# A change to a kernel

A Trainium2 kernel in raw Bass. Each change is traced through the code before it is run; then its result is given, and at the end why.

## The inputs

From the reference program:

~~~python
kernel_name = 'mk_seq_postln_d1_jaxref_r8_1f2560'
_drawn_inputs = setup_inputs
def setup_inputs(seed: int=0):
    np.random.seed(seed)
    _w = jnp.asarray
    def _L0_attn_setup():
        import jax, jax.numpy as jnp
        import numpy as np
        import math
        NUM_HEADS = 16
        key = jax.random.key(seed)
        ks = jax.random.split(key, 5)
        B, S, D = (2, 256, 256)
        scale = 1.0 / math.sqrt(D)
        return {'x': jax.random.normal(ks[0], (B, S, D), dtype=jnp.float32), 'Wq': jax.random.normal(ks[1], (D, D), dtype=jnp.float32) * scale, 'Wk': jax.random.normal(ks[2], (D, D), dtype=jnp.float32) * scale, 'Wv': jax.random.normal(ks[3], (D, D), dtype=jnp.float32) * scale, 'Wp': jax.random.normal(ks[4], (D, D), dtype=jnp.float32) * scale}
    _L0_attn_in = _L0_attn_setup()
    def _L0_ffn_setup():
        import jax, jax.numpy as jnp
        import numpy as np
        H, I, E, K = (256, 96, 8, 2)
        NUM_LOADED = 8
        key = jax.random.key(seed)
        ks = jax.random.split(key, 5)
        scale = 0.02
        return {'hidden_states': jax.random.normal(ks[0], (2, 128, H), dtype=jnp.float32), 'router_w': jax.random.normal(ks[1], (E, H), dtype=jnp.float32) * scale, 'gate_w': jax.random.normal(ks[2], (E, I, H), dtype=jnp.float32) * scale, 'up_w': jax.random.normal(ks[3], (E, I, H), dtype=jnp.float32) * scale, 'down_w': jax.random.normal(ks[4], (E, H, I), dtype=jnp.float32) * scale}
    _L0_ffn_in = _L0_ffn_setup()
    _d = {'L0_attn_x': _L0_attn_in['x'], 'L0_attn_Wq': _L0_attn_in['Wq'], 'L0_attn_Wk': _L0_attn_in['Wk'], 'L0_attn_Wv': _L0_attn_in['Wv'], 'L0_attn_Wp': _L0_attn_in['Wp'], 'L0_ffn_router_w': _L0_ffn_in['router_w'], 'L0_ffn_gate_w': _L0_ffn_in['gate_w'], 'L0_ffn_up_w': _L0_ffn_in['up_w'], 'L0_ffn_down_w': _L0_ffn_in['down_w']}
    _x0 = _d['L0_attn_x']
    _d['L0_attn_x'] = jax.random.normal(jax.random.fold_in(jax.random.key(seed), 1), (2, 512, 256), dtype=_x0.dtype)
    del _x0
    return _d
def setup_inputs(seed=0):
    import zlib
    import numpy as np
    out = dict(_drawn_inputs(seed))
    spreads = {}
    factors = {'L0_ffn_router_w': 8.0,
     'L0_ffn_gate_w': 7.777,
     'L0_ffn_up_w': 7.713,
     'L0_ffn_down_w': 7.692}
    for name, (base, spread) in spreads.items():
        noise = np.random.default_rng([zlib.crc32(name.encode()), seed]).standard_normal(out[name].shape)
        drawn = base * np.exp(spread * noise) if base else spread * noise
        out[name] = jnp.asarray(drawn.astype(out[name].dtype))
    for name, factor in factors.items():
        out[name] = (out[name] * factor).astype(out[name].dtype)
    return out
~~~

## The kernel

This version passes the check below. Parts that the changes do not touch are left out, as marked.

~~~python
from contextlib import ExitStack
import concourse.bass as bass
from concourse import mybir
F32 = mybir.dt.float32
F32R = mybir.dt.float32r
BF16 = mybir.dt.bfloat16
U32 = mybir.dt.uint32
ALU = mybir.AluOpType
ACT = mybir.ActivationFunctionType
AX = mybir.AxisListType
P = 128
B, S, D = 2, 512, 256
H, HD = 16, 16
KC = D // P
NT = S // P
QH = 4
NQ = H // QH
G = B * NQ
E, I = 8, 96
EI = E * I
FC = EI // P
EPS = 1e-5
SCALE = HD ** -0.5
MASKED = -1e30
STACK = 4 * HD
MAXROW = 96
SLOTS = 3
SEG = [0, 512, 896, 1152]
PTW = 1280
VW = 32
UNITS1 = [(3, [h]) for h in range(4)] + [(2, [h]) for h in range(4)] + [(1, [0, 1]), (1, [2, 3]), (0, [0, 1, 2, 3])]
UNITS2 = [(3 - t, hs) for t, hs in UNITS1]
NU = len(UNITS1)
CONSTS = 7 + 2 * SLOTS
CONSTS_ALL = CONSTS + E + 7
MASK_AFTER = [4, 8, 10, 11]
LEAD = NU + 5
def chain(b):
    return [("OTR", b, 0), ("OTR", b, 1), ("Y", b, 0), ("Y", b, 1), ("LN1", b, 0), ("XT", b, 0), ("XT", b, 1),
            ("RL", b, 0), ("RT", b, 0), ("RC", b, 0)]
def make_plan():
    plan = [("PROJ", 0, n) for n in range(4)] + [("V", 0, n) for n in range(4)]
    second = [("PROJ", 1, n) for n in range(4)] + [("V", 1, n) for n in range(4)]
    links = []
    for s in range(G * NU + LEAD):
        if s < G * NU:
            plan.append(("S1", s // NU, s % NU))
        if s >= 2 and second:
            plan.append(second.pop(0))
        if s >= NU and s % NU == 0 and s <= G * NU:
            plan.append(("NM", s // NU - 1, 0))
        if s >= LEAD:
            g, u = divmod(s - LEAD, NU)
            plan.append(("S2", g, u))
            if g >= 1 and u in (2, 4, 6, 8):
                plan.append(("PV", g - 1, u // 2 - 1))
            if g >= 1 and u == 9:
                plan.append(("OC", g - 1, 0))
            if g >= 1 and u == 10:
                plan.append(("OT", g - 1, 0))
                if g == NQ:
                    links = chain(0)
            if links and u % 2 and u < 10:
                plan.append(links.pop(0))
            if g in (1, 2, 3) and u in (1, 3, 5, 7):
                plan.append(("GH", 0, 4 * (g - 1) + u // 2))
    plan += links
    links = chain(1)
    plan += [("PV", G - 1, j) for j in range(NT)] + [("OC", G - 1, 0), ("GU", 0, 0), ("OT", G - 1, 0)]
    n_links = {1: 2, 2: 3, 3: 0, 4: 3, 5: 1, 6: 0, 7: 1}
    for n in range(1, B * FC + 3):
        if n < B * FC:
            plan.append(("GU", n // FC, n % FC))
        for _ in range(n_links.get(n, 0)):
            plan.append(links.pop(0))
        if n - 1 < B * FC:
            plan.append(("CB", (n - 1) // FC, (n - 1) % FC))
        if 0 <= n - 2 < B * FC:
            plan.append(("DN", (n - 2) // FC, (n - 2) % FC))
            if (n - 2) % FC == FC - 1:
                plan.append(("LN2", (n - 2) // FC, 0))
    assert not links
    return plan
PLAN = make_plan()
MISC = {s: n for n, s in enumerate([s for s in PLAN if s[0] in ("OT", "OTR", "Y", "XT", "RL", "RT", "RC")])}
PROJ_BANK = {s: n for n, s in enumerate([s for s in PLAN if s[0] in ("PROJ", "V")])}
def layer_kernel(nc, xT_d, x_d, wqkv_d, wp_d, wr_d, wgu_d, wd_d, out_d):
    with ExitStack() as ctx:
        def sb(name, shape, dt=F32):
            return ctx.enter_context(nc.sbuf_tensor(name, shape, dt))
        def sem(name):
            return ctx.enter_context(nc.semaphore(name))
# ... lines 93 to 95 left out
        gu_raw = early[:, 0:KC * 2 * EI].rearrange("p (k n) -> p k n", k=KC)
        wp = sb("wp", [P, KC, D])
        wd_raw = sb("wd_raw", [P, FC, D])
# ... lines 99 to 102 left out
        gu_hi = qk[0][:, 0:3].rearrange("p a k n -> p (a k n)").rearrange("p (k n) -> p k n", k=KC)
        gu_lo = qk[1][:, 0:3].rearrange("p a k n -> p (a k n)").rearrange("p (k n) -> p k n", k=KC)
# ... lines 105 to 107 left out
        h_hl = flat[0][:, 0:3 * 2 * S].rearrange("p (r a n) -> p r a n", r=3, a=2)
        wd_hl = flat[2][:, 0:2 * FC * D].rearrange("p (a c n) -> p a c n", a=2, c=FC)
        pt = sb("pt", [P, 2, QH, PTW])
        temps = pt[:, 0].rearrange("p h n -> p (h n)")
        silu_g = temps[:, 0:2 * S].rearrange("p (r n) -> p r n", r=2)
        gated = temps[:, 2 * S:4 * S].rearrange("p (r n) -> p r n", r=2)
        hidden = temps[:, 4 * S:6 * S].rearrange("p (r n) -> p r n", r=2)
        ot = sb("ot", [P, 2, S])
        attn = sb("attn", [P, NT, D])
        attnT = sb("attnT", [P, KC, S])
        x1T = sb("x1T", [P, 2, B, KC, S], F32R)
        mx = sb("mx", [P, 2, NT, QH])
        nm = [sb("nm_hi", [QH, S], F32R), sb("nm_lo", [QH, S], F32R)]
        rden = sb("rden", [P, 2, NT, QH])
        stats = sb("stats", [P, 2 * B * NT, 6])
        mv = sb("mv", [P, 2 * B * NT, 2])
        std = sb("std", [P, 2 * B * NT])
        rstd = sb("rstd", [P, 2 * B * NT])
        lgT = sb("lgT", [2 * E, S])
        lg2 = sb("lg2", [P, NT, E])
# ... lines 128 to 138 left out
        ident = sb("ident", [P, P])
        identb = sb("identb", [P, P], BF16)
        maskb = sb("maskb", [P, P], BF16)
        spread = attnT[0:2 * E].rearrange("p k n -> p (k n)")[:, 0:EI]
        spread_r = sb("spread_r", [2 * E, EI], F32R)
        iota_e = sb("iota_e", [P, E])
        eps = sb("eps", [P, 1])
        bank = [ctx.enter_context(nc.psum_tensor(f"bank{n}", [P, 512], F32)) for n in range(8)]
        s1_bank, s2_bank, pv_bank, nm_bank, misc = bank[0:3], bank[3:5], bank[5], bank[6], bank[7]
        proj_bank = bank[3:7]
        ffn_bank, coef_bank, y_bank = bank[0:3], bank[6], bank[3:5]
        def gate_bank(n):
            return ffn_bank[2 * n % 3]
        def up_bank(n):
            return ffn_bank[(2 * n + 1) % 3]
        ld_xT = [sem(f"ld_xT{b}") for b in range(B)]
        ld_wp, ld_x, ld_wr, ld_gu, ld_wd = (sem(n) for n in ("ld_wp", "ld_x", "ld_wr", "ld_gu", "ld_wd"))
        ld_w = [sem(f"ld_w{n}") for n in "qkv"]
        consts = sem("consts")
        pool_own = sem("pool_own")
# ... lines 159 to 165 left out
        nm_t = sem("nm_t")
        nm_hi = sem("nm_hi_done")
        nm_lo = sem("nm_lo_done")
# ... lines 169 to 172 left out
        pv = sem("pv")
        ot_copied = sem("ot_copied")
        m_full = sem("m_full")
        m_read = sem("m_read")
        dve_own = sem("dve_own")
        attn_done = sem("attn_done")
        attnT_done = sem("attnT_done")
        stat_done = sem("stat_done")
        std_done = sem("std_done")
        ln_done = sem("ln_done")
        x1T_hi = sem("x1T_hi")
        x1T_done = sem("x1T_done")
# ... lines 185 to 189 left out
        gu_hi_done = sem("gu_hi_done")
        gu_split = sem("gu_split")
        wd_split = sem("wd_split")
# ... lines 193 to 197 left out
        hid = sem("hid")
        hid_hi = sem("hid_hi")
        hid_lo = sem("hid_lo")
        down = sem("down")
        y_read = sem("y_read")
        stored = sem("stored")
        block = ctx.enter_context(nc.Block())
        @block.sync
        def _(sp):
            sp.dma_start(xT[:, :, 0:S], xT_d[:, :, 0:S]).then_inc(ld_xT[0], 16)
            sp.dma_start(wqkv[:, 0], wqkv_d[:, 0]).then_inc(ld_w[0], 16)
            sp.dma_start(wqkv[:, 2], wqkv_d[:, 2]).then_inc(ld_w[2], 16)
            def fill(g):
                b, c, r = g // NQ, g % NQ // 2, 64 * (g % 2)
                sp.wait_ge(qk_lo, 4 * b + 2 * c + 2)
                sp.wait_ge(qk_hi, 4 * b + 2 * c + 2)
                if g >= SLOTS:
                    sp.wait_ge(s2, NU * (g - SLOTS + 1))
                for side, parts in ((0, (0, 1, 0, 1)), (1, (2, 2, 3, 3))):
                    for n, part in enumerate(parts):
                        sp.dma_start(stacks[HD * n:HD * n + HD, g % SLOTS, side, :, :].bitcast(F32),
                                     qk[b][r:r + 64, part, c, :].bitcast(F32)).then_inc(filled[g % SLOTS], 16)
            fill(0)
            sp.dma_start(xT[:, :, S:2 * S], xT_d[:, :, S:2 * S]).then_inc(ld_xT[1], 16)
            fill(1)
            fill(2)
            sp.dma_start(x[:, :, :], x_d).then_inc(ld_x, 16)
            sp.dma_start(wp[:, :, :], wp_d).then_inc(ld_wp, 16)
            sp.dma_start(wr_raw[:, :, :], wr_d).then_inc(ld_wr, 16)
            sp.dma_start(wd_raw[:, :, :], wd_d).then_inc(ld_wd, 16)
            for step, g, u in PLAN:
                if step == "NM":
                    sp.wait_ge(nm_hi, g + 1)
                    sp.wait_ge(nm_lo, g + 1)
                    for n in range(2):
                        sp.dma_start(stacks[MAXROW + n:MAXROW + n + 1, g % SLOTS, 1, :, :].bitcast(F32),
                                     nm[n][:, :].bitcast(F32)).then_inc(nm_in, 16)
                    if g == 0:
                        sp.wait_ge(proj, len(PROJ_BANK))
                        sp.dma_start(gu_raw, wgu_d).then_inc(ld_gu, 16)
                if step == "S2" and u == NU - 1 and g + SLOTS < G:
                    fill(g + SLOTS)
                if step == "LN2":
                    sp.wait_ge(ln_done, 2 + g + 1)
                    sp.dma_start(out_d[:, g * NT:(g + 1) * NT, :], x[:, g * NT:(g + 1) * NT, :]).then_inc(stored, 16)
            sp.wait_ge(stored, 16 * B)
        @block.gpsimd
        def _(pool):
            made = 0
            def make(ins):
                nonlocal made
                made += 1
                ins.then_inc(consts, 1)
                pool.wait_ge(consts, made)
            make(nc.gpsimd.memset(ident[:, :], 0.0))
            make(nc.gpsimd.affine_select(out=ident[:, :], in_=ident[:, :], compare_op=ALU.not_equal, fill=1.0, base=0,
# ... lines 254 to 261 left out
            make(nc.gpsimd.memset(vv[:, :, :, HD:HD + 1], 1.0))
            make(nc.gpsimd.memset(vv[:, :, :, HD + 1:VW], 0.0))
            assert made == CONSTS
            make(nc.gpsimd.memset(eps[:, :], EPS))
            for e in range(E):
                make(nc.gpsimd.memset(iota_e[:, e:e + 1], float(e)))
            make(nc.gpsimd.memset(spread[:, :], 0.0))
# ... lines 269 to 272 left out
            make(nc.gpsimd.tensor_copy(spread_r[:, :], spread[:, :]))
            pool.wait_ge(ld_wr, 16)
            make(nc.gpsimd.tensor_copy(wr[:, :, 0:E], wr_raw[:, :, :]))
            make(nc.gpsimd.tensor_tensor(wr[:, :, E:2 * E], wr_raw[:, :, :], wr[:, :, 0:E].bitcast(F32), ALU.subtract))
            assert made == CONSTS_ALL
            own = 0
            pieces = [(k, slice(n * 256, n * 256 + 256)) for k in range(KC) for n in range(6)]
            for step, g, u in PLAN:
                if step == "S2" and u + 1 in MASK_AFTER:
                    j = MASK_AFTER.index(u + 1)
                    pool.wait_ge(exp_done, NU * g + u + 1)
                    v = pt[:, g % 2, :, SEG[j]:SEG[j] + P]
                    nc.gpsimd.affine_select(out=v, in_=v, compare_op=ALU.is_ge, fill=0.0, base=0,
                                            pattern=[[0, QH], [1, P]], channel_multiplier=-1).then_inc(masked, 1)
                    if g == 5 and j == 0:
                        for n in range(SLOTS):
                            pool.wait_ge(filled[n], 128 * ((G - 1 - n) // SLOTS + 1))
                    if g >= 5:
                        for k, cols in pieces[4 * (g - 5) + j:4 * (g - 5) + j + 1]:
                            n = 4 * (g - 5) + j
                            pool.wait_ge(gu_hi_done, n + 1)
                            nc.gpsimd.tensor_tensor(gu_lo[:, k, cols], gu_raw[:, k, cols], gu_hi[:, k, cols].bitcast(F32),
                                                    ALU.subtract).then_inc(gu_split, 1)
                    if g >= 6 and j >= 1:
                        c = 3 * (g - 6) + j - 1
                        if c == 0:
                            pool.wait_ge(ld_wd, 16)
                        nc.gpsimd.tensor_copy(wd_hl[:, 0, c, :], wd_raw[:, c, :]).then_inc(pool_own, 1)
                        own += 1
                        pool.wait_ge(pool_own, own)
                        nc.gpsimd.tensor_tensor(wd_hl[:, 1, c, :], wd_raw[:, c, :], wd_hl[:, 0, c, :].bitcast(F32),
                                                ALU.subtract).then_inc(wd_split, 1)
                if step == "CB":
                    n = FC * g + u
                    pool.wait_ge(hid_hi, n + 1)
                    if n >= 3:
                        pool.wait_ge(down, n - 2)
                    nc.gpsimd.tensor_tensor(h_hl[:, n % 3, 1, :], hidden[:, n % 2, :], h_hl[:, n % 3, 0, :].bitcast(F32),
                                            ALU.subtract).then_inc(hid_lo, 1)
        @block.scalar
        def _(act):
            act.dma_start(wqkv[:, 1], wqkv_d[:, 1]).then_inc(ld_w[1], 16)
            for step, g, u in PLAN:
                if step == "PROJ":
                    act.wait_ge(proj, PROJ_BANK[step, g, u] + 1)
                    nc.scalar.copy(qk[g][:, 2 * (u % 2), u // 2, :], proj_bank[PROJ_BANK[step, g, u] % 4][:, :]).then_inc(qk_hi, 1)
                elif step == "V":
                    act.wait_ge(proj, PROJ_BANK[step, g, u] + 1)
                    nc.scalar.copy(vv[:, g * NT + u, :, 0:HD],
                                   proj_bank[PROJ_BANK[step, g, u] % 4][:, 0:D].rearrange("p (h d) -> p h d", h=H)).then_inc(v_done, 1)
                elif step == "GH":
                    if u == 0:
                        act.wait_ge(ld_gu, 16)
                        act.wait_ge(filled[0], 256)
                        act.wait_ge(filled[1], 128)
                        act.wait_ge(filled[2], 128)
                    k, cols = u // 6, slice(u % 6 * 256, u % 6 * 256 + 256)
                    nc.scalar.copy(gu_hi[:, k, cols], gu_raw[:, k, cols]).then_inc(gu_hi_done, 1)
                elif step == "NM":
                    act.wait_ge(nm_t, g + 1)
                    if g >= 1:
                        act.wait_ge(nm_in, 32 * g)
                    nc.scalar.mul(nm[0][:, :], nm_bank[0:QH, :], -1.0).then_inc(nm_hi, 1)
                elif step == "S2":
                    j, heads = UNITS2[u]
                    w = S - P * j
                    n = NU * g + u
                    act.wait_ge(s2, n + 1)
                    if g >= 2 and u == 0:
                        act.wait_ge(pv, NT * (g - 1))
                    nc.scalar.activation(pt[:, g % 2, heads[0]:heads[-1] + 1, SEG[j]:SEG[j] + w],
                                         s2_bank[n % 2][:, 0:w * len(heads)].rearrange("p (h n) -> p h n", h=len(heads)),
                                         ACT.Exp, scale=SCALE).then_inc(exp_done, 1)
                elif step == "OC":
                    act.wait_ge(pv, NT * (g + 1))
                    if g >= 2:
                        act.wait_ge(m_full, MISC["OT", g - 2, 0] + 1)
                    nc.scalar.copy(ot[:, g % 2, :], pv_bank[:, :]).then_inc(ot_copied, 1)
                elif step == "OTR":
                    act.wait_ge(m_full, MISC[step, g, u] + 1)
                    if g == 0 and u == 0:
                        act.wait_ge(consts, CONSTS_ALL)
                    nc.scalar.copy(attnT[:, u, :], misc[:, :]).then_inc(m_read, 1)
                elif step == "LN1":
                    act.wait_ge(stat_done, NT * (g + 1))
                    act.wait_ge(consts, CONSTS_ALL)
                    nc.scalar.activation(std[:, NT * g:NT * g + NT], mv[:, NT * g:NT * g + NT, 1], ACT.Sqrt,
                                         bias=eps[:, :]).then_inc(std_done, 1)
                elif step == "LN2":
                    n = NT * (B + g)
                    act.wait_ge(stat_done, n + NT)
                    nc.scalar.activation(std[:, n:n + NT], mv[:, n:n + NT, 1], ACT.Sqrt, bias=eps[:, :]).then_inc(std_done, 1)
                elif step == "XT":
                    act.wait_ge(m_full, MISC[step, g, u] + 1)
                    nc.scalar.copy(x1T[:, 0, g, u, :], misc[:, :]).then_inc(x1T_hi, 1)
                elif step == "RL":
                    act.wait_ge(m_full, MISC[step, g, u] + 1)
                    nc.scalar.copy(lgT[:, :], misc[0:2 * E, :]).then_inc(m_read, 1)
                elif step == "RT":
                    act.wait_ge(gap_done, g + 1)
                    nc.scalar.activation(th[:, :], gap[:, :], ACT.Tanh, scale=0.5).then_inc(th_done, 1)
                elif step == "GU":
                    n = FC * g + u
                    act.wait_ge(gate, n + 1)
                    if n == 0:
                        act.wait_ge(pv, NT * G)
                    if n >= 2:
                        act.wait_ge(gated_done, n - 1)
                    nc.scalar.activation(silu_g[:, n % 2, :], gate_bank(n)[:, :], ACT.Silu).then_inc(silu_done, 1)
                    if n == B * FC - 1:
                        nc.scalar.preload_act_table(ACT.Sqrt)
                elif step == "CB":
                    n = FC * g + u
                    act.wait_ge(hid, n + 1)
                    if n >= 3:
                        act.wait_ge(down, n - 2)
                    nc.scalar.copy(h_hl[:, n % 3, 0, :], hidden[:, n % 2, :]).then_inc(hid_hi, 1)
        @block.vector
        def _(dve):
            own = 0
            def then(ins):
                nonlocal own
                own += 1
                ins.then_inc(dve_own, 1)
                dve.wait_ge(dve_own, own)
            def norm_stats(n):
                then(nc.vector.bn_stats(stats[:, n, :], x[:, n % (B * NT), :]))
                nc.vector.bn_aggr(mv[:, n, :], stats[:, n, :]).then_inc(stat_done, 1)
            def norm_apply(first, count):
                dve.wait_ge(std_done, first // NT + 1)
                then(nc.vector.reciprocal(rstd[:, first:first + NT], std[:, first:first + NT]))
                for n in range(first, first + NT):
                    t = n % (B * NT)
                    last = nc.vector.tensor_scalar(x[:, t, :], x[:, t, :], mv[:, n, 0:1], rstd[:, n:n + 1],
                                                   ALU.subtract, ALU.mult)
                last.then_inc(ln_done, 1)
            for step, g, u in PLAN:
                if step == "PROJ":
# ... lines 411 to 413 left out
                    nc.vector.tensor_tensor(qk[g][:, side + 1, u // 2, :], proj_bank[n % 4][:, :],
                                            qk[g][:, side, u // 2, :].bitcast(F32), ALU.subtract).then_inc(qk_lo, 1)
                elif step == "S1":
                    t, heads = UNITS1[u]
                    w = P * (t + 1)
                    n = NU * g + u
                    dve.wait_ge(s1, n + 1)
                    nc.vector.tensor_reduce(mx[:, g % 2, t, heads[0]:heads[-1] + 1],
                                            s1_bank[n % 3][:, 0:w * len(heads)].rearrange("p (h n) -> p h n", h=len(heads)),
                                            AX.X, ALU.max).then_inc(s1_read, 1)
                elif step == "NM":
                    dve.wait_ge(nm_hi, g + 1)
                    nc.vector.scalar_tensor_tensor(out=nm[1][:, :], in0=nm_bank[0:QH, :], scalar=-1.0,
                                                   in1=nm[0][:, :].bitcast(F32), op0=ALU.mult,
                                                   op1=ALU.subtract).then_inc(nm_lo, 1)
                elif step == "OT":
                    m = misc[:, :].rearrange("p (t h c) -> p t h c", t=NT, h=QH)
# ... lines 431 to 433 left out
                    then(nc.vector.reciprocal(rden[:, g % 2], m[:, :, :, HD]))
                    q = g % NQ
                    o = attn[:, :, q * 64:q * 64 + 64].rearrange("p t (h d) -> p t h d", h=QH)
                    for t in range(NT):
                        last = nc.vector.tensor_tensor(o[:, t], m[:, t, :, 0:HD],
                                                       rden[:, g % 2, t, :].unsqueeze(2).to_broadcast([P, QH, HD]), ALU.mult)
                        if t < NT - 1:
                            continue
                        last.then_inc(attn_done, 1)
                    dve.wait_ge(attn_done, g + 1)
                    nc.vector.engine_nop().then_inc(m_read, 1) if False else dve.sem_inc(m_read, 1)
                elif step == "Y":
                    dve.wait_ge(m_full, MISC[step, g, u] + 1)
                    if g == 0 and u == 0:
                        dve.wait_ge(ld_x, 16)
                    t = g * NT + 2 * u
                    own_x = x[:, t:t + 2, :].rearrange("p t n -> p (t n)")
                    nc.vector.tensor_tensor(own_x, misc[:, :], own_x, ALU.add).then_inc(m_read, 1)
                    dve.wait_ge(m_read, MISC[step, g, u] + 1)
                    norm_stats(t)
                    norm_stats(t + 1)
                elif step == "LN1":
                    norm_apply(NT * g, NT)
                elif step == "LN2":
                    dve.wait_ge(down, FC * (g + 1))
                    for u2 in range(2):
                        t = g * NT + 2 * u2
                        own_x = x[:, t:t + 2, :].rearrange("p t n -> p (t n)")
                        nc.vector.tensor_tensor(own_x, y_bank[u2][:, :], own_x, ALU.add).then_inc(y_read, 1)
                        dve.wait_ge(y_read, 2 * g + u2 + 1)
                        norm_stats(B * NT + t)
                        norm_stats(B * NT + t + 1)
                    norm_apply(NT * (B + g), NT)
                elif step == "XT":
                    dve.wait_ge(x1T_hi, KC * g + u + 1)
                    nc.vector.tensor_tensor(x1T[:, 1, g, u, :], misc[:, :], x1T[:, 0, g, u, :].bitcast(F32),
                                            ALU.subtract).then_inc(x1T_done, 1)
                    dve.wait_ge(x1T_done, KC * g + u + 1)
                    dve.sem_inc(m_read, 1)
                elif step == "RT":
                    m = misc[:, 0:NT * 2 * E].rearrange("p (t n) -> p t n", t=NT)
                    dve.wait_ge(m_full, MISC[step, g, u] + 1)
                    then(nc.vector.tensor_copy(lg2[:, :, :], m[:, :, E:2 * E]))
                    nc.vector.tensor_tensor(lg[:, :, :], m[:, :, 0:E], lg2[:, :, :], ALU.add).then_inc(m_read, 1)
                    dve.wait_ge(m_read, MISC[step, g, u] + 1)
                    for t in range(NT):
                        last = nc.vector.max(top[:, t, :], lg[:, t, :])
# ... lines 481 to 499 left out
                    nc.vector.tensor_tensor(coefhl[:, :, E:2 * E], coef[:, :, :], coefhl[:, :, 0:E],
                                            ALU.subtract).then_inc(coef_done, 1)
                elif step == "RC":
                    dve.wait_ge(m_full, MISC[step, g, u] + 1)
                    nc.vector.tensor_copy(coefT[:, g, :], misc[0:2 * E, :]).then_inc(coefT_done, 1)
                    dve.wait_ge(coefT_done, g + 1)
                    dve.sem_inc(m_read, 1)
                elif step == "GU":
                    n = FC * g + u
                    dve.wait_ge(silu_done, n + 1)
                    if n >= 2:
                        dve.wait_ge(hid, n - 1)
                    dve.wait_ge(up, n + 1)
                    nc.vector.tensor_tensor(gated[:, n % 2, :], up_bank(n)[:, :], silu_g[:, n % 2, :],
                                            ALU.mult).then_inc(gated_done, 1)
                elif step == "CB":
                    n = FC * g + u
                    dve.wait_ge(coefs, n + 1)
                    dve.wait_ge(gated_done, n + 1)
                    if n >= 2:
                        dve.wait_ge(hid_lo, n - 1)
                    nc.vector.tensor_tensor(hidden[:, n % 2, :], coef_bank[:, :], gated[:, n % 2, :],
                                            ALU.mult).then_inc(hid, 1)
        @block.tensor
        def _(pe):
            def misc_free(step):
                if MISC[step] >= 1:
                    pe.wait_ge(m_read, MISC[step])
            for step, g, u in PLAN:
                if step in ("PROJ", "V"):
                    n = PROJ_BANK[step, g, u]
                    if g == 0 and (step == "PROJ" and u < 2 or step == "V" and u == 0):
                        pe.wait_ge(ld_w[1 - u % 2 if step == "PROJ" else 2], 16)
                    if n == 0 or step == "PROJ" and g == 1 and u == 0:
                        pe.wait_ge(ld_xT[g], 16)
# ... lines 535 to 564 left out
                elif step == "NM":
# ... lines 566 to 568 left out
                        pe.wait_ge(v_done, 8)
                    else:
                        pe.wait_ge(nm_lo, g)
                    for t in range(NT):
                        last = nc.tensor.transpose(nm_bank[0:QH, t * P:t * P + P], mx[:, g % 2, t, :], ident[:, :])
                    last.then_inc(nm_t, 1)
                elif step == "S2":
                    j, heads = UNITS2[u]
                    w = S - P * j
# ... lines 578 to 618 left out
                    last.then_inc(m_full, 1)
                elif step == "XT":
                    misc_free((step, g, u))
                    pe.wait_ge(ln_done, g + 1)
                    for t in range(NT):
                        last = nc.tensor.transpose(misc[:, t * P:t * P + P], x[:, g * NT + t, u * P:u * P + P], ident[:, :])
                    last.then_inc(m_full, 1)
                elif step == "RL":
                    misc_free((step, g, u))
                    pe.wait_ge(x1T_done, KC * (g + 1))
                    pe.wait_ge(consts, CONSTS_ALL)
                    for k in range(KC):
                        for part in (1, 0):
# ... lines 632 to 673 left out
                elif step == "DN":
                    n = FC * g + u
                    pe.wait_ge(hid_hi, n + 1)
                    pe.wait_ge(hid_lo, n + 1)
                    if n == 0:
                        pe.wait_ge(wd_split, FC)
                        pe.wait_ge(exp_done, NU * G)
                    if u == 0 and g >= 1:
                        pe.wait_ge(y_read, 2 * g)
                    for t in range(NT):
                        for part, w in ((1, 0), (0, 1), (0, 0)):
                            last = nc.tensor.matmul(y_bank[t // 2][:, t % 2 * D:t % 2 * D + D],
                                                    h_hl[:, n % 3, part, t * P:t * P + P], wd_hl[:, w, u, :],
                                                    start=(u == 0 and t % 2 == 0 and part == 1),
                                                    stop=(u == FC - 1 and part == 0 and w == 0), skip_group_check=True)
                    last.then_inc(down, 1)
def kernel(L0_attn_x, L0_attn_Wq, L0_attn_Wk, L0_attn_Wv, L0_attn_Wp, L0_ffn_router_w, L0_ffn_gate_w, L0_ffn_up_w, L0_ffn_down_w):
    import numpy as np
    import concourse.bacc as bacc
    from concourse.bass_utils import run_bass_kernel_spmd
    def rows(a):
        return np.ascontiguousarray(a.reshape(-1, P, a.shape[1]).transpose(1, 0, 2))
    def by_group(w):
        return w.T.reshape(D, NQ, QH, HD).transpose(0, 1, 3, 2).reshape(D, D)
    x = np.asarray(L0_attn_x).reshape(B * S, D)
    wq, wk, wv, wp = (np.asarray(w) for w in (L0_attn_Wq, L0_attn_Wk, L0_attn_Wv, L0_attn_Wp))
    gate, up, down = (np.asarray(w) for w in (L0_ffn_gate_w, L0_ffn_up_w, L0_ffn_down_w))
    arrays = {
        "xT": rows(x.T), "x": rows(x),
        "wqkv": np.ascontiguousarray(np.stack([rows(by_group(wq)), rows(by_group(wk)), rows(wv.T)], axis=1)),
        "wp": rows(wp.T), "wr": rows(np.asarray(L0_ffn_router_w).T),
        "wgu": rows(np.concatenate([gate.reshape(EI, D).T, up.reshape(EI, D).T], axis=1)),
        "wd": rows(down.transpose(0, 2, 1).reshape(EI, D)),
    }
    nc = bacc.Bacc("TRN2", target_bir_lowering=False, num_devices=1)
    aps = [nc.dram_tensor(n + "_dram", a.shape, mybir.dt.from_np(a.dtype), kind="ExternalInput").ap() for n, a in arrays.items()]
    out = nc.dram_tensor("out_dram", [P, B * NT, D], F32, kind="ExternalOutput").ap()
    layer_kernel(nc, *aps, out)
    r = run_bass_kernel_spmd(nc, [{n + "_dram": a for n, a in arrays.items()}], core_ids=[0])
    return np.ascontiguousarray(r.results[0]["out_dram"].transpose(1, 0, 2)).reshape(B, S, D)
~~~

## The check

Each version is built for the chip and then run in the instruction-level simulator with its race detector on. The run must end, and the outputs must be finite and agree with the reference within bounds. A version can fail by a data race, a semaphore race, a deadlock, NaN or inf, wrong values, a read of memory that it has not written, or a refusal by the build. The simulator fills memory that was never written with NaN and refuses most reads of bytes that still belong to an earlier tile.

## Change 1, to the kernel above

~~~diff
--- before.py
+++ after.py
@@ -66,19 +66,21 @@
                 plan.append(("GH", 0, 4 * (g - 1) + u // 2))
     plan += links
     links = chain(1)
-    plan += [("PV", G - 1, j) for j in range(NT)] + [("OC", G - 1, 0), ("GU", 0, 0), ("OT", G - 1, 0)]
-    n_links = {1: 2, 2: 3, 3: 0, 4: 3, 5: 1, 6: 0, 7: 1}
-    for n in range(1, B * FC + 3):
+    plan += [("GU", 0, 0)] + [("PV", G - 1, j) for j in range(NT)] + [("OC", G - 1, 0), ("GU", 0, 1), ("OT", G - 1, 0)]
+    n_links = {2: 2, 3: 2, 4: 1, 5: 2, 6: 1, 7: 1, 8: 1}
+    for n in range(2, B * FC + 3):
         if n < B * FC:
             plan.append(("GU", n // FC, n % FC))
         for _ in range(n_links.get(n, 0)):
             plan.append(links.pop(0))
-        if n - 1 < B * FC:
-            plan.append(("CB", (n - 1) // FC, (n - 1) % FC))
-        if 0 <= n - 2 < B * FC:
-            plan.append(("DN", (n - 2) // FC, (n - 2) % FC))
-            if (n - 2) % FC == FC - 1:
-                plan.append(("LN2", (n - 2) // FC, 0))
+        if 0 <= n - 3 < B * FC:
+            plan.append(("HL", (n - 3) // FC, (n - 3) % FC))
+        if n - 2 < B * FC:
+            plan.append(("CB", (n - 2) // FC, (n - 2) % FC))
+        if 0 <= n - 3 < B * FC:
+            plan.append(("DN", (n - 3) // FC, (n - 3) % FC))
+            if (n - 3) % FC == FC - 1:
+                plan.append(("LN2", (n - 3) // FC, 0))
     assert not links
     return plan
 PLAN = make_plan()
@@ -110,18 +112,18 @@
         pt = sb("pt", [P, 2, QH, PTW])
         temps = pt[:, 0].rearrange("p h n -> p (h n)")
         silu_g = temps[:, 0:2 * S].rearrange("p (r n) -> p r n", r=2)
-        gated = temps[:, 2 * S:4 * S].rearrange("p (r n) -> p r n", r=2)
-        hidden = temps[:, 4 * S:6 * S].rearrange("p (r n) -> p r n", r=2)
+        gated = temps[:, 2 * S:5 * S].rearrange("p (r n) -> p r n", r=3)
+        hidden = temps[:, 5 * S:7 * S].rearrange("p (r n) -> p r n", r=2)
         ot = sb("ot", [P, 2, S])
         attn = sb("attn", [P, NT, D])
         attnT = sb("attnT", [P, KC, S])
         x1T = sb("x1T", [P, 2, B, KC, S], F32R)
-        mx = sb("mx", [P, 2, NT, QH])
-        nm = [sb("nm_hi", [QH, S], F32R), sb("nm_lo", [QH, S], F32R)]
+        mx = sb("mx", [P, 2, QH, NT])
+        nm = [sb("nm_hi", [QH * NT, P], F32R), sb("nm_lo", [QH * NT, P], F32R)]
         rden = sb("rden", [P, 2, NT, QH])
         stats = sb("stats", [P, 2 * B * NT, 6])
         mv = sb("mv", [P, 2 * B * NT, 2])
-        std = sb("std", [P, 2 * B * NT])
+        var_eps = sb("var_eps", [P, 2 * B * NT])
         rstd = sb("rstd", [P, 2 * B * NT])
         lgT = sb("lgT", [2 * E, S])
         lg2 = sb("lg2", [P, NT, E])
@@ -142,7 +144,7 @@
         spread = attnT[0:2 * E].rearrange("p k n -> p (k n)")[:, 0:EI]
         spread_r = sb("spread_r", [2 * E, EI], F32R)
         iota_e = sb("iota_e", [P, E])
-        eps = sb("eps", [P, 1])
+        minus_half = sb("minus_half", [P, 2])
         bank = [ctx.enter_context(nc.psum_tensor(f"bank{n}", [P, 512], F32)) for n in range(8)]
         s1_bank, s2_bank, pv_bank, nm_bank, misc = bank[0:3], bank[3:5], bank[5], bank[6], bank[7]
         proj_bank = bank[3:7]
@@ -178,7 +180,7 @@
         attn_done = sem("attn_done")
         attnT_done = sem("attnT_done")
         stat_done = sem("stat_done")
-        std_done = sem("std_done")
+        rstd_done = sem("rstd_done")
         ln_done = sem("ln_done")
         x1T_hi = sem("x1T_hi")
         x1T_done = sem("x1T_done")
@@ -238,9 +240,10 @@
                 if step == "S2" and u == NU - 1 and g + SLOTS < G:
                     fill(g + SLOTS)
                 if step == "LN2":
-                    sp.wait_ge(ln_done, 2 + g + 1)
-                    sp.dma_start(out_d[:, g * NT:(g + 1) * NT, :], x[:, g * NT:(g + 1) * NT, :]).then_inc(stored, 16)
-            sp.wait_ge(stored, 16 * B)
+                    for t in range(g * NT, g * NT + NT, 2):
+                        sp.wait_ge(ln_done, (B * NT + t) // 2 + 1)
+                        sp.dma_start(out_d[:, t:t + 2, :], x[:, t:t + 2, :]).then_inc(stored, 16)
+            sp.wait_ge(stored, 16 * B * NT // 2)
         @block.gpsimd
         def _(pool):
             made = 0
@@ -262,7 +265,7 @@
             make(nc.gpsimd.memset(vv[:, :, :, HD:HD + 1], 1.0))
             make(nc.gpsimd.memset(vv[:, :, :, HD + 1:VW], 0.0))
             assert made == CONSTS
-            make(nc.gpsimd.memset(eps[:, :], EPS))
+            make(nc.gpsimd.memset(minus_half[:, :], -0.5))
             for e in range(E):
                 make(nc.gpsimd.memset(iota_e[:, e:e + 1], float(e)))
             make(nc.gpsimd.memset(spread[:, :], 0.0))
@@ -276,7 +279,11 @@
             make(nc.gpsimd.tensor_tensor(wr[:, :, E:2 * E], wr_raw[:, :, :], wr[:, :, 0:E].bitcast(F32), ALU.subtract))
             assert made == CONSTS_ALL
             own = 0
-            pieces = [(k, slice(n * 256, n * 256 + 256)) for k in range(KC) for n in range(6)]
+            def then(ins):
+                nonlocal own
+                own += 1
+                ins.then_inc(pool_own, 1)
+                pool.wait_ge(pool_own, own)
             for step, g, u in PLAN:
                 if step == "S2" and u + 1 in MASK_AFTER:
                     j = MASK_AFTER.index(u + 1)
@@ -287,28 +294,24 @@
                     if g == 5 and j == 0:
                         for n in range(SLOTS):
                             pool.wait_ge(filled[n], 128 * ((G - 1 - n) // SLOTS + 1))
-                    if g >= 5:
-                        for k, cols in pieces[4 * (g - 5) + j:4 * (g - 5) + j + 1]:
-                            n = 4 * (g - 5) + j
-                            pool.wait_ge(gu_hi_done, n + 1)
-                            nc.gpsimd.tensor_tensor(gu_lo[:, k, cols], gu_raw[:, k, cols], gu_hi[:, k, cols].bitcast(F32),
-                                                    ALU.subtract).then_inc(gu_split, 1)
-                    if g >= 6 and j >= 1:
-                        c = 3 * (g - 6) + j - 1
-                        if c == 0:
-                            pool.wait_ge(ld_wd, 16)
-                        nc.gpsimd.tensor_copy(wd_hl[:, 0, c, :], wd_raw[:, c, :]).then_inc(pool_own, 1)
-                        own += 1
-                        pool.wait_ge(pool_own, own)
-                        nc.gpsimd.tensor_tensor(wd_hl[:, 1, c, :], wd_raw[:, c, :], wd_hl[:, 0, c, :].bitcast(F32),
-                                                ALU.subtract).then_inc(wd_split, 1)
-                if step == "CB":
-                    n = FC * g + u
-                    pool.wait_ge(hid_hi, n + 1)
-                    if n >= 3:
-                        pool.wait_ge(down, n - 2)
-                    nc.gpsimd.tensor_tensor(h_hl[:, n % 3, 1, :], hidden[:, n % 2, :], h_hl[:, n % 3, 0, :].bitcast(F32),
-                                            ALU.subtract).then_inc(hid_lo, 1)
+                    for n in range(2 * j, 2 * j + 2) if g == 5 else range(8 + j, 9 + j) if g == 6 else ():
+                        k, cols = n // 6, slice(n % 6 * 256, n % 6 * 256 + 256)
+                        pool.wait_ge(gu_hi_done, n + 1)
+                        nc.gpsimd.tensor_tensor(gu_lo[:, k, cols], gu_raw[:, k, cols], gu_hi[:, k, cols].bitcast(F32),
+                                                ALU.subtract).then_inc(gu_split, 1)
+                    if g == G - 1 and j == NT - 1:
+                        pool.wait_ge(ld_wd, 16)
+                        for c in range(FC):
+                            then(nc.gpsimd.tensor_copy(wd_hl[:, 0, c, :], wd_raw[:, c, :]))
+                            nc.gpsimd.tensor_tensor(wd_hl[:, 1, c, :], wd_raw[:, c, :], wd_hl[:, 0, c, :].bitcast(F32),
+                                                    ALU.subtract).then_inc(wd_split, 1)
+                if step == "LN1" or step == "LN2":
+                    first = NT * g if step == "LN1" else NT * (B + g)
+                    for n in range(first, first + NT, 2):
+                        pool.wait_ge(stat_done, n + 2)
+                        then(nc.gpsimd.tensor_scalar(var_eps[:, n:n + 2], mv[:, n:n + 2, 1], EPS, None, ALU.add))
+                        nc.gpsimd.tensor_tensor(rstd[:, n:n + 2], var_eps[:, n:n + 2], minus_half[:, :],
+                                                ALU.pow).then_inc(rstd_done, 1)
         @block.scalar
         def _(act):
             act.dma_start(wqkv[:, 1], wqkv_d[:, 1]).then_inc(ld_w[1], 16)
@@ -332,7 +335,7 @@
                     act.wait_ge(nm_t, g + 1)
                     if g >= 1:
                         act.wait_ge(nm_in, 32 * g)
-                    nc.scalar.mul(nm[0][:, :], nm_bank[0:QH, :], -1.0).then_inc(nm_hi, 1)
+                    nc.scalar.mul(nm[0][:, :], nm_bank[0:QH * NT, 0:P], -1.0).then_inc(nm_hi, 1)
                 elif step == "S2":
                     j, heads = UNITS2[u]
                     w = S - P * j
@@ -353,15 +356,6 @@
                     if g == 0 and u == 0:
                         act.wait_ge(consts, CONSTS_ALL)
                     nc.scalar.copy(attnT[:, u, :], misc[:, :]).then_inc(m_read, 1)
-                elif step == "LN1":
-                    act.wait_ge(stat_done, NT * (g + 1))
-                    act.wait_ge(consts, CONSTS_ALL)
-                    nc.scalar.activation(std[:, NT * g:NT * g + NT], mv[:, NT * g:NT * g + NT, 1], ACT.Sqrt,
-                                         bias=eps[:, :]).then_inc(std_done, 1)
-                elif step == "LN2":
-                    n = NT * (B + g)
-                    act.wait_ge(stat_done, n + NT)
-                    nc.scalar.activation(std[:, n:n + NT], mv[:, n:n + NT, 1], ACT.Sqrt, bias=eps[:, :]).then_inc(std_done, 1)
                 elif step == "XT":
                     act.wait_ge(m_full, MISC[step, g, u] + 1)
                     nc.scalar.copy(x1T[:, 0, g, u, :], misc[:, :]).then_inc(x1T_hi, 1)
@@ -375,17 +369,15 @@
                     n = FC * g + u
                     act.wait_ge(gate, n + 1)
                     if n == 0:
-                        act.wait_ge(pv, NT * G)
+                        act.wait_ge(pv, NT * (G - 1))
                     if n >= 2:
                         act.wait_ge(gated_done, n - 1)
                     nc.scalar.activation(silu_g[:, n % 2, :], gate_bank(n)[:, :], ACT.Silu).then_inc(silu_done, 1)
-                    if n == B * FC - 1:
-                        nc.scalar.preload_act_table(ACT.Sqrt)
                 elif step == "CB":
                     n = FC * g + u
                     act.wait_ge(hid, n + 1)
                     if n >= 3:
-                        act.wait_ge(down, n - 2)
+                        act.wait_ge(down, 2 * (n - 2))
                     nc.scalar.copy(h_hl[:, n % 3, 0, :], hidden[:, n % 2, :]).then_inc(hid_hi, 1)
         @block.vector
         def _(dve):
@@ -398,12 +390,11 @@
             def norm_stats(n):
                 then(nc.vector.bn_stats(stats[:, n, :], x[:, n % (B * NT), :]))
                 nc.vector.bn_aggr(mv[:, n, :], stats[:, n, :]).then_inc(stat_done, 1)
-            def norm_apply(first, count):
-                dve.wait_ge(std_done, first // NT + 1)
-                then(nc.vector.reciprocal(rstd[:, first:first + NT], std[:, first:first + NT]))
-                for n in range(first, first + NT):
-                    t = n % (B * NT)
-                    last = nc.vector.tensor_scalar(x[:, t, :], x[:, t, :], mv[:, n, 0:1], rstd[:, n:n + 1],
+            def norm_apply(n):
+                dve.wait_ge(rstd_done, n // 2 + 1)
+                for i in range(n, n + 2):
+                    t = i % (B * NT)
+                    last = nc.vector.tensor_scalar(x[:, t, :], x[:, t, :], mv[:, i, 0:1], rstd[:, i:i + 1],
                                                    ALU.subtract, ALU.mult)
                 last.then_inc(ln_done, 1)
             for step, g, u in PLAN:
@@ -418,12 +409,12 @@
                     w = P * (t + 1)
                     n = NU * g + u
                     dve.wait_ge(s1, n + 1)
-                    nc.vector.tensor_reduce(mx[:, g % 2, t, heads[0]:heads[-1] + 1],
+                    nc.vector.tensor_reduce(mx[:, g % 2, heads[0]:heads[-1] + 1, t],
                                             s1_bank[n % 3][:, 0:w * len(heads)].rearrange("p (h n) -> p h n", h=len(heads)),
                                             AX.X, ALU.max).then_inc(s1_read, 1)
                 elif step == "NM":
                     dve.wait_ge(nm_hi, g + 1)
-                    nc.vector.scalar_tensor_tensor(out=nm[1][:, :], in0=nm_bank[0:QH, :], scalar=-1.0,
+                    nc.vector.scalar_tensor_tensor(out=nm[1][:, :], in0=nm_bank[0:QH * NT, 0:P], scalar=-1.0,
                                                    in1=nm[0][:, :].bitcast(F32), op0=ALU.mult,
                                                    op1=ALU.subtract).then_inc(nm_lo, 1)
                 elif step == "OT":
@@ -434,14 +425,10 @@
                     then(nc.vector.reciprocal(rden[:, g % 2], m[:, :, :, HD]))
                     q = g % NQ
                     o = attn[:, :, q * 64:q * 64 + 64].rearrange("p t (h d) -> p t h d", h=QH)
-                    for t in range(NT):
-                        last = nc.vector.tensor_tensor(o[:, t], m[:, t, :, 0:HD],
-                                                       rden[:, g % 2, t, :].unsqueeze(2).to_broadcast([P, QH, HD]), ALU.mult)
-                        if t < NT - 1:
-                            continue
-                        last.then_inc(attn_done, 1)
+                    nc.vector.tensor_tensor(o, m[:, :, :, 0:HD], rden[:, g % 2].unsqueeze(3).to_broadcast([P, NT, QH, HD]),
+                                            ALU.mult).then_inc(attn_done, 1)
                     dve.wait_ge(attn_done, g + 1)
-                    nc.vector.engine_nop().then_inc(m_read, 1) if False else dve.sem_inc(m_read, 1)
+                    dve.sem_inc(m_read, 1)
                 elif step == "Y":
                     dve.wait_ge(m_full, MISC[step, g, u] + 1)
                     if g == 0 and u == 0:
@@ -453,17 +440,19 @@
                     norm_stats(t)
                     norm_stats(t + 1)
                 elif step == "LN1":
-                    norm_apply(NT * g, NT)
+                    norm_apply(NT * g)
+                    norm_apply(NT * g + 2)
                 elif step == "LN2":
-                    dve.wait_ge(down, FC * (g + 1))
-                    for u2 in range(2):
-                        t = g * NT + 2 * u2
+                    for m in range(2):
+                        dve.wait_ge(down, 2 * (FC * g + FC - 1) + m + 1)
+                        t = g * NT + 2 * m
                         own_x = x[:, t:t + 2, :].rearrange("p t n -> p (t n)")
-                        nc.vector.tensor_tensor(own_x, y_bank[u2][:, :], own_x, ALU.add).then_inc(y_read, 1)
-                        dve.wait_ge(y_read, 2 * g + u2 + 1)
+                        nc.vector.tensor_tensor(own_x, y_bank[m][:, :], own_x, ALU.add).then_inc(y_read, 1)
+                        dve.wait_ge(y_read, 2 * g + m + 1)
                         norm_stats(B * NT + t)
                         norm_stats(B * NT + t + 1)
-                    norm_apply(NT * (B + g), NT)
+                    norm_apply(NT * (B + g))
+                    norm_apply(NT * (B + g) + 2)
                 elif step == "XT":
                     dve.wait_ge(x1T_hi, KC * g + u + 1)
                     nc.vector.tensor_tensor(x1T[:, 1, g, u, :], misc[:, :], x1T[:, 0, g, u, :].bitcast(F32),
@@ -507,19 +496,22 @@
                 elif step == "GU":
                     n = FC * g + u
                     dve.wait_ge(silu_done, n + 1)
-                    if n >= 2:
-                        dve.wait_ge(hid, n - 1)
+                    if n >= 3:
+                        dve.wait_ge(hid, n - 2)
                     dve.wait_ge(up, n + 1)
-                    nc.vector.tensor_tensor(gated[:, n % 2, :], up_bank(n)[:, :], silu_g[:, n % 2, :],
+                    nc.vector.tensor_tensor(gated[:, n % 3, :], up_bank(n)[:, :], silu_g[:, n % 2, :],
                                             ALU.mult).then_inc(gated_done, 1)
                 elif step == "CB":
                     n = FC * g + u
                     dve.wait_ge(coefs, n + 1)
                     dve.wait_ge(gated_done, n + 1)
-                    if n >= 2:
-                        dve.wait_ge(hid_lo, n - 1)
-                    nc.vector.tensor_tensor(hidden[:, n % 2, :], coef_bank[:, :], gated[:, n % 2, :],
+                    nc.vector.tensor_tensor(hidden[:, n % 2, :], coef_bank[:, :], gated[:, n % 3, :],
                                             ALU.mult).then_inc(hid, 1)
+                elif step == "HL":
+                    n = FC * g + u
+                    dve.wait_ge(hid_hi, n + 1)
+                    nc.vector.tensor_tensor(h_hl[:, n % 3, 1, :], hidden[:, n % 2, :], h_hl[:, n % 3, 0, :].bitcast(F32),
+                                            ALU.subtract).then_inc(hid_lo, 1)
         @block.tensor
         def _(pe):
             def misc_free(step):
@@ -569,9 +561,8 @@
                         pe.wait_ge(v_done, 8)
                     else:
                         pe.wait_ge(nm_lo, g)
-                    for t in range(NT):
-                        last = nc.tensor.transpose(nm_bank[0:QH, t * P:t * P + P], mx[:, g % 2, t, :], ident[:, :])
-                    last.then_inc(nm_t, 1)
+                    nc.tensor.transpose(nm_bank[0:QH * NT, 0:P], mx[:, g % 2].rearrange("p h t -> p (h t)"),
+                                        ident[:, :]).then_inc(nm_t, 1)
                 elif step == "S2":
                     j, heads = UNITS2[u]
                     w = S - P * j
@@ -619,7 +610,7 @@
                     last.then_inc(m_full, 1)
                 elif step == "XT":
                     misc_free((step, g, u))
-                    pe.wait_ge(ln_done, g + 1)
+                    pe.wait_ge(ln_done, 2 * (g + 1))
                     for t in range(NT):
                         last = nc.tensor.transpose(misc[:, t * P:t * P + P], x[:, g * NT + t, u * P:u * P + P], ident[:, :])
                     last.then_inc(m_full, 1)
@@ -686,7 +677,8 @@
                                                     h_hl[:, n % 3, part, t * P:t * P + P], wd_hl[:, w, u, :],
                                                     start=(u == 0 and t % 2 == 0 and part == 1),
                                                     stop=(u == FC - 1 and part == 0 and w == 0), skip_group_check=True)
-                    last.then_inc(down, 1)
+                        if t % 2:
+                            last.then_inc(down, 1)
 def kernel(L0_attn_x, L0_attn_Wq, L0_attn_Wk, L0_attn_Wv, L0_attn_Wp, L0_ffn_router_w, L0_ffn_gate_w, L0_ffn_up_w, L0_ffn_down_w):
     import numpy as np
     import concourse.bacc as bacc
~~~

### Trace

1. The hunks, in order.
- Plan tail: GU(0,0) moves ahead of PV(7,*), GU(0,1) ahead of OT(7), CB lags GU by two, a new HL step appears, and DN lags by three.
- Buffers: `gated` gets three slots, `hidden` moves to 5S:7S of `pt[:,0]`, `mx` becomes [h,t], `nm` becomes [16,128], `std` becomes `var_eps`, `eps` becomes `minus_half`.
- SP: output leaves as pairs of row tiles. Pool: the gu/wd splits are re-timed, the CB work goes, and LN rstd by `ALU.pow` arrives.
- ACT: Sqrt steps removed, GU 0 waits a lower `pv`, CB waits doubled `down`. DVE: paired norms, 4-D OT multiply, HL.
- PE: one NM transpose, `ln_done` 2*(g+1), two `down` increments per DN.

2. Plan by hand. The `n_links` values sum to 2+2+1+2+1+1+1 = 10, the length of `chain(1)`, so `assert not links` holds.
- n=2: GU2, OTR, OTR, CB0. n=3: GU3, Y, Y, HL0, CB1, DN0. n=4: GU4, LN1, HL1, CB2, DN1.
- n=5: GU5, XT, XT, HL2, CB3, DN2. n=6: GU(1,0), RL. n=7: RT. n=8: RC, HL5, CB(1,0), DN5, LN2(0). n=14: HL11, DN11, LN2(1).
- GU(1,0) follows XT(1,*), CB(1,0) follows RC(1), and LN2(0) follows LN1(1). Each cross-engine wait traced below names work at an earlier plan position, or an earlier link inside one step, so no cycle forms.

3. Does GU 0 overwrite live probabilities? `silu_g` lies in `pt[:,0]`, last holding group 6. ACT waits `pv` >= 4*7 = 28, which is PV of groups 0 to 6. Group 7 uses `pt[:,1]`. DVE writes `gated` after `silu_done`. `hidden` ends at 7*512 = 3584 of 4*1280 = 5120 elements. No overlap with group 7.

4. `gated` rotation: GU n writes slot n%3, last read by CB n-3; `dve.wait_ge(hid, n - 2)` is exactly CB n-3 complete. For n=3 that is hid>=1. On the plan CB0 (n=2) precedes GU3. `silu_g` keeps `gated_done` n-1. Both rotations are covered.

5. `h_hl` and `hidden`. DN increments `down` at t=1 and t=3, so DN m-3 complete is 2*(m-2), ACT's threshold. For m=3 it is 2, for m=11 it is 18. HL m waits `hid_hi` m+1, which sits behind that ACT wait, so part 1 is free too. PE's DN m still waits `hid_lo` m+1, and HL m precedes DN m. CB m on DVE overwrites `hidden[m%2]`: ACT's read of m-2 was waited for by HL m-2, and HL m-2 itself, a read before a write, is an earlier DVE instruction than CB m-1, whose `hid` m ACT waits before it raises `hid_hi` m, which HL m-1 waits ahead of CB m. Between them stands CB m-1, which waits on `coefs` and `gated_done`. HL's read of `hidden` is ordered by hid, then `hid_hi`. The removed `hid_lo` wait is therefore replaced.

6. LN2 early read: `down` >= 2*(FC*g+5)+1 = 11 for g=0 is DN5's t=1, after the last write to `y_bank[0]`; PE then writes `y_bank[1]`, another bank. The second trip waits 12. For g=1: 23 and 24. DN(1,0) waits `y_read` 2, both adds done. The bank-granular collision rule is respected.

7. LN counters. Pool waits `stat_done` n+2 and increments `rstd_done` per pair: LN1 gives 1,2 then 3,4, LN2 gives 5,6 then 7,8. DVE waits n//2+1: 1,2,3,4,5,6,7,8. `ln_done` rises identically; XT waits 2 and 4; SP waits (8+t)//2+1 = 5,6,7,8. `stored` gets four times 16 = 64, equal to 16*2*4//2. The DVE read of `mv` is ordered through `stat_done` and `rstd_done`. LN2's add on x follows LN1's write via XT and `down`.

8. New Pool operands: `var_eps` and `minus_half` [P,2] in SBUF, `mv[:, n:n+2, 1]` strided. `minus_half` replaces `eps` one for one, so CONSTS_ALL stands, and `make` waits after it. The add is waited by `then` before pow reads it. Is `pow` allowed in a Pool tensor_tensor? The Trainium skill does not say; Pool is the most flexible engine, and no printed rule refuses it. The base is variance plus 1e-5, positive, so no NaN. This remains the unproved legality.

9. Splits on Pool: g==5 gives n=0..7 over j=0..3, g==6 gives 8..11, all twelve. GH 0..11 is placed in groups 1 to 3. The `filled` waits at g==5, j==0 still precede the first `gu_lo` write. At g==7, j==3 six wd pairs give `wd_split` 6 = FC. They write later than before, so the old slot's readers are no closer. `pool_own` counts only through `then`, so its values match.

10. NM: UNITS1 writes every (h,t) of `mx`. The transpose of [128,16] gives [16,128], row h*4+t. The DMA to `[1,QH,S]` flattens h*512+t*128+c, the wanted order, 2048 elements. Does a shape mismatch build? `fill` copies [64,512] into [16,4,512], so element-count matching is accepted. ACT and DVE read `nm_bank[0:16, 0:128]`, exactly what the transpose writes. PE's `nm_lo` g wait and ACT's `nm_in` 32*g are kept.

11. OT: `o`, `m[:, :, :, 0:HD]` and the broadcast each have three free dims. The Trainium skill's DVE operand page gives tensor_tensor three 3-D patterns, and its SBUF page keeps the partition count apart from the step pairs. Only one input is in PSUM. `rden` is waited by `then`; `attn_done` is waited before `m_read` rises.

12. PE's own GU and CB waits are in left-out lines that the diff does not alter. Bank reuse by arithmetic: gate n reuses up n-2, up n reuses gate n-1, both earlier in the new plan on ACT and DVE. GU 0 uses banks 0 to 2, whose S1 reductions all precede NM(7), so the move ahead of PV has no printed conflict.

13. Weighing: no certain or possible fault was found. The riskiest new access is DVE's HL/CB sharing of `hidden` and `h_hl`, closed by `dve.wait_ge(hid_hi, n + 1)` with ACT's `act.wait_ge(down, 2 * (n - 2))`. The residue is the builder's view of Pool `pow` and the 4-D multiply. The forecast is a pass.

Verdict before the run: it passes the check (chance of passing: 86 in 100).

### Result

The version passed the check.

## Why change 1 passed

A near version deadlocked:

~~~text
DeadlockException: Deadlock detected!
simulate(): machine quiescent with 13 timeline(s) still parked — deadlock:
  Core 0: DVE waits for PE, PE waits for DVE.
  Core 0: DVE is stuck at I-1233 (EventSemaphore, just before kernel.py:508): coefs (Sem150) is 6 and must be >= 7. PE I-2504 (Matmult, kernel.py:663) would add 1, but comes 1 instruction after I-2503, where PE is stuck; 5 more instructions would add to it.
  Core 0: PE is stuck at I-2503 (EventSemaphore, just before kernel.py:663): coefT_done (Sem144) is 1 and must be >= 2. DVE I-1236 (TensorCopy, kernel.py:493) would add 1, but comes 2 instructions after I-1233, where DVE is stuck.
[cut]
~~~

From that version to this one:

~~~diff
--- before.py
+++ after.py
@@ -72,10 +72,10 @@
         if n < B * FC:
             plan.append(("GU", n // FC, n % FC))
+        for _ in range(n_links.get(n, 0)):
+            plan.append(links.pop(0))
         if 0 <= n - 3 < B * FC:
             plan.append(("HL", (n - 3) // FC, (n - 3) % FC))
         if n - 2 < B * FC:
             plan.append(("CB", (n - 2) // FC, (n - 2) % FC))
-        for _ in range(n_links.get(n, 0)):
-            plan.append(links.pop(0))
         if 0 <= n - 3 < B * FC:
             plan.append(("DN", (n - 3) // FC, (n - 3) % FC))
~~~

The tightest place is the order of the router's last link and the first coefficient product of batch 1. DVE's RC step writes `coefT[:, g, :]` and increments `coefT_done`; DVE's CB step waits `dve.wait_ge(coefs, n + 1)`, which PE raises.

With the printed `n_links`, RC(1) is popped at n=8, the tenth link. The same trip appends CB(1,0), since n-2 = 6. Here the `links.pop(0)` loop stands before the HL and CB lines, so both queues meet RC(1) first, then CB(1,0).

In the near version the loop stood after CB. The message shows the result. DVE stuck at `coefs` 6, needing 7, is CB(1,0) after six CB steps of batch 0. PE stuck at `coefT_done` 1, needing 2, sits just before the matmul that would add to `coefs`. The increment comes from the DVE TensorCopy two instructions behind DVE's own wait: RC(1).

The deciding rule comes from the code and the message: each engine walks PLAN in order, so a wait may not stand ahead of the instruction, on its own queue, that the awaited increment needs. PE's wait is in left-out lines; the message names it. The new HL and CB rotation is separately kept by `dve.wait_ge(hid_hi, n + 1)` and `down` at 2*(n-2).

The trace in hindsight. Step 2 decided it: it placed RC at n=8 before CB(1,0) and said "CB(1,0) follows RC(1)", the order the near version breaks. Step 13 named another place, `hidden` and `h_hl`, as riskiest.

Step 12 is false in "GU 0 uses banks 0 to 2": `gate_bank(0)` is bank 0 and `up_bank(0)` is bank 1; bank 2 is first used by GU 1. Its conclusion stands, since all S1 reductions precede NM(7).

Step 12 rested on PE waits in left-out lines, and step 10 took the shape of `stacks` from a left-out line. The pass settles for the check that Pool `pow`, the 4-D multiply and the reshaped `nm` DMA are accepted. On the chip they were not run.

To carry over. When a plan shared by in-order engine queues is re-timed, place the producer of each batch's table (here RC) and its first consumer (here CB) by trip number, including their order inside one trip.
